# A change to a kernel

A Trainium2 kernel in raw Bass. Each change is traced through the code before it is run; then its result is given, and at the end why.

## The kernel

This version passes the check below. Parts that the changes do not touch are left out, as marked.

~~~python
import math
from contextlib import ExitStack
import concourse.bass as bass
from concourse import mybir
ALU = mybir.AluOpType
ACT = mybir.ActivationFunctionType
AX = mybir.AxisListType
F32 = mybir.dt.float32
F16 = mybir.dt.float16
BF16 = mybir.dt.bfloat16
P = 128
LN_EPS = 1e-5
RMS_EPS = 1e-5
U_EPS = 1e-6
W_UP = 64.0
QKV_UP = 16.0
MASKED = -60000.0
EXP_SET = "natural_log_exp_and_others"
LAST, THIS, NEXT = -1, 0, 1
# ... lines 20 to 39 stand in the diff
     ("yt", 3, THIS), ("v", 0, 1, NEXT), ("gate", 0, NEXT), ("t", 0, NEXT), ("t", 1, NEXT)],
# ... lines 41 to 49 stand in the diff
     ("qk", 1, 3, NEXT), ("yt", 5, THIS), ("a", 6, NEXT), ("qkn", 1, 2, NEXT), ("qkn", 1, 3, NEXT)],
    [("s", 14, THIS), ("pl", 14, THIS), ("gl", 1, NEXT), ("pv", 13, THIS), ("a", 7, NEXT), ("gate", 1, NEXT)],
    [("s", 15, THIS), ("wp", 2, THIS), ("nm", 0, NEXT), ("yt", 6, THIS), ("pl", 15, THIS), ("t", 4, NEXT),
     ("t", 5, NEXT), ("pv", 14, THIS), ("t", 6, NEXT)],
]
BODY = sum(SLOTS, [])
PART = {
    "lead": [s for s in BODY if s[-1] == NEXT],
    "first": [s for s in BODY if s[-1] != LAST],
    "body": BODY,
    "final": [s for s in BODY if s[-1] != NEXT],
    "tail": [s for s in BODY if s[-1] == LAST],
}
# ... lines 63 to 73 stand in the diff
def macaron(nc: bass.Bass, x, Wq, Wk, Wv, Wproj, q_rms_w, k_rms_w, omega, u, W1, b1, W2, b2, scale, out):
    B, T, C = x.shape
    H, D = u.shape
    HD = H * D
    F = W1.shape[0]
    TB = T // P
    FB = F // P
# ... lines 81 to 86 stand in the diff
    assert units("body") % len(RING) == 0
    REGION = {0: (0, 512), 1: (512, 384), 3: (896, 128), 2: (1024, 256)}
    SCOLS = 1280
    SBANK = [((0,), 0, 512), ((1, 3), 512, 512), ((2,), 1024, 256)]
    with ExitStack() as ctx:
        def sb(name, shape, dt=F32):
            return ctx.enter_context(nc.sbuf_tensor(name, shape, dt))
        def sem(name):
            return ctx.enter_context(nc.semaphore(name))
        ps = ctx.enter_context(nc.psum_tensor("ps", [P, 8, 512], F32))
        Y_BANK = 3
        ident = sb("ident", [P, P])
        ident16 = sb("ident16", [P, P], F16)
        causal16 = sb("causal16", [P, P], F16)
# ... lines 101 to 107 stand in the diff
        wqkv_h = sb("wqkv_h", [P, 3 * HD], F16)
        wqkv_l = sb("wqkv_l", [P, 3 * HD], F16)
        wp_h = sb("wp_h", [P, NP, C], F16)
        wp_l = sb("wp_l", [P, NP, C], F16)
        wu = sb("wu", [P, H])
# ... lines 113 to 120 stand in the diff
        kw = sb("kw", [P, 1])
        qws = sb("qws", [P, 1])
        kws = sb("kws", [P, 1])
        om = sb("om", [P, H])
# ... lines 125 to 129 left out
        x_in = sb("x_in", [P, TB, C])
        x_1 = sb("x_1", [P, TB, C])
        x_att = sb("x_att", [P, TB, C])
        x_2 = sb("x_2", [P, TB, C])
        x_out = sb("x_out", [P, TB, C])
        NORMS = ("a", "att", "c")
        stats = {n: sb(f"stats_{n}", [P, TB, 6]) for n in NORMS}
        mv = {n: sb(f"mv_{n}", [P, TB, 2]) for n in NORMS}
        veps = {n: sb(f"veps_{n}", [P, TB]) for n in NORMS}
        lnv = {n: sb(f"lnv_{n}", [P, TB]) for n in NORMS}
        rstd = {n: sb(f"rstd_{n}", [P, TB]) for n in NORMS}
        z = {n: sb(f"z_{n}", [P, TB, C]) for n in ("a", "att")}
# ... lines 142 to 150 stand in the diff
        hid = sb("hid", [P, FB, T])
        hid_l = sb("hid_l", [P, FB, T], F16)
        sq = sb("sq", [P, 2, 2, 512])
        ss = sb("ss", [P, TB, 2 * HH])
        ssl = sb("ssl", [P, TB, 2 * HH])
        rs = sb("rs", [P, TB, 2 * HH])
        qkn = sb("qkn", [P, 2, HH // 2, TB * P])
        v_buf = sb("v_buf", [P, 2 * TB * H * (D + 1)], F16)
        v_hl = v_buf[:, :].rearrange("p (a t h n) -> p a t h n", a=2, t=TB, h=H)
        q1 = sb("q1", [P, H, T], F16)
        k1 = sb("k1", [P, H, T], F16)
        q2 = sb("q2", [P, H, T], F16)
        k2 = sb("k2", [P, H, T], F16)
# ... lines 164 to 169 left out
        gate = sb("gate", [P, TB, HH])
# ... lines 171 to 186 left out
        hid_h = hid[:, :, :].bitcast(BF16)[:, :, 1::2]
# ... lines 188 to 197 left out
        s_wffn = sem("s_wffn")
        s_wload = sem("s_wload")
        s_unit = sem("s_unit")
        s_const = sem("s_const")
        s_icol = sem("s_icol")
        s_rows16 = sem("s_rows16")
# ... lines 204 to 220 left out
        s_grow = sem("s_grow")
        s_mrow = sem("s_mrow")
        s_var = {n: sem(f"s_var_{n}") for n in NORMS}
        s_lnv = {n: sem(f"s_lnv_{n}") for n in NORMS}
# ... lines 225 to 230 stand in the diff
        s_sq = sem("s_sq")
        s_sqsum = sem("s_sqsum")
        s_ssl = sem("s_ssl")
        s_rs = sem("s_rs")
# ... lines 235 to 249 left out
        def row_of(a):
            return a.rearrange("(o n) -> o n", o=1)
        class Part:
            def __init__(self, part, before, rounds=0):
                self.part, self.before, self.rounds = part, before, rounds
# ... lines 255 to 261 stand in the diff
            def bank(self, stage, i=0):
                return ps[:, RING[self.unit(stage, i)[0]], :]
            def room(self, eng, stage, i=0):
                r, uses = self.unit(stage, i)
                if not (isinstance(uses, int) and uses == 0):
                    eng.wait_ge(work_taken[r], uses)
            def full(self, eng, stage, i=0):
                r, uses = self.unit(stage, i)
                eng.wait_ge(work_full[r], uses + 1)
            def taken(self, eng, stage, i=0, then=None):
                r, uses = self.unit(stage, i)
                if then is None or self.unit(then)[0] != r:
                    eng.wait_ge(work_taken[r], uses + 1)
            def filled_by(self, ins, stage, i=0):
                ins.then_inc(work_full[self.unit(stage, i)[0]], 1)
            def taken_by(self, ins, stage, i=0):
                ins.then_inc(work_taken[self.unit(stage, i)[0]], 1)
        def run(eng, do, at_part=None):
            def stages(part, b):
                for s in PART[part.part]:
                    if s[0] in do:
                        do[s[0]](part, s, b + s[-1], *s[1:-1])
            n = units("lead")
            stages(Part("lead", 0), -1)
            stages(Part("first", n), 0)
            n += units("first")
            if at_part:
                at_part("body")
            with eng.Fori(1, B - 1) as b:
                stages(Part("body", n, (b - 1) * (units("body") // len(RING))), b)
            if at_part:
                at_part("final")
            n += (B - 2) * units("body")
            stages(Part("final", n), B - 1)
            stages(Part("tail", n + units("final")), B)
        @block.sync
        def _(sp):
            sp.dma_start(w1ld, W1.rearrange("(a p) n -> p a n", p=P)).then_inc(s_wffn, 16)
# ... lines 300 to 306 stand in the diff
                sp.dma_start(ub, row_of(u.rearrange("h d -> (h d)")).broadcast_to([P, HD])).then_inc(s_wload, 16)
                sp.dma_start(kwb[:, :], row_of(k_rms_w).broadcast_to([P, D])).then_inc(s_wload, 16)
                for i, w in enumerate((Wq, Wk, Wv)):
                    sp.dma_start(wld[:, i * HD:(i + 1) * HD], w).then_inc(s_wload, 16)
                sp.dma_start(wpl, Wproj.rearrange("(a p) n -> p a n", p=P)).then_inc(s_wload, 16)
                for n in range(2):
                    sp.dma_start(qw[n * D:(n + 1) * D, :], q_rms_w.rearrange("(p o) -> p o", o=1)).then_inc(s_unit, 16)
                    sp.dma_start(kw[n * D:(n + 1) * D, :], k_rms_w.rearrange("(p o) -> p o", o=1)).then_inc(s_unit, 16)
                sp.wait_ge(s_rows16, 1)
                sp.dma_start(q1[GROW:GROW + 4, :, :], rows16[0:4, :].unsqueeze(1).broadcast_to([4, H, T])).then_inc(s_rows, 16)
                sp.wait_ge(s_zeros, 1)
                sp.dma_start(k1[MROW:MROW + 1, :, :], rows16[4:5, :].unsqueeze(1).broadcast_to([1, H, T])).then_inc(s_rows, 16)
            def load_x(part, s, b, n):
                if n == "a":
                    if not (isinstance(b, int) and b == 0):
# ... lines 322 to 327 stand in the diff
                        sp.dma_start(dst[:, hf * HH + n:(hf + 1) * HH:2, :],
                                     qkn16[n * D:(n + 1) * D, j, :, lo * T:(lo + 1) * T]).then_inc(done, 16)
                sp.wait_ge(s_hi, b * H + (hf + 1) * HH)
                place(q1[0:D, :, :], 0, 0, s_grow)
                place(k1[0:D, :, :], 1, 0, s_grow)
                part.taken(sp, ("gr", *s[1:]))
                for r in range(4):
                    sp.dma_start(k1[GROW + r:GROW + r + 1, hf * HH:(hf + 1) * HH, :],
# ... lines 336 to 338 left out
                part.taken(sp, ("t", 4 * hf + 3, s[-1]), 1)
                place(q2[D:P, :, :], 0, 1, s_dup)
                place(k2[0:D, :, :], 1, 1, s_dup)
            def max_rows(part, s, b, hf):
                part.taken(sp, s)
                sp.dma_start(q1[MROW:MROW + 1, hf * HH:(hf + 1) * HH, :], nmt[:, :]).then_inc(s_mrow, 16)
            def rows_and_parts(part, s, b, hf):
                gate_rows(part, ("gr", *s[1:]), b, hf)
# ... lines 347 to 357 stand in the diff
            g = nc.gpsimd
            g.memset(ident[:, :], 0.0).then_inc(s_const, 1)
# ... lines 360 to 366 stand in the diff
                   allow_small_or_imprecise_dtypes=True).then_inc(s_icol, 1)
            for t, n in ((rms_eps, RMS_EPS), (half, 0.5)):
                g.memset(t[:, :], n).then_inc(s_const, 1)
# ... lines 370 to 376 stand in the diff
            g.affine_select(out=causal16[:, :], in_=causal16[:, :], compare_op=ALU.is_ge, fill=MASKED, base=0,
# ... lines 378 to 388 stand in the diff
            def gate_weights(part, s, b):
                u3 = ub.rearrange("p (h n) -> p h n", h=H)
                uk3 = uk.rearrange("p (h n) -> p h n", h=H)
                k3 = wld[:, HD:2 * HD].rearrange("p (h n) -> p h n", h=H)
                pool.wait_ge(s_wload, 16 * 6)
                g.tensor_tensor(uk3, k3, u3, ALU.mult).then_inc(s_uk, 1)
                pool.wait_ge(s_uk, 1)
                g.tensor_tensor(uk3, uk3, kwb[:, :].unsqueeze(1).broadcast_to([P, H, D]), ALU.mult).then_inc(s_uk, 1)
# ... lines 397 to 399 left out
            def prepared(part, s, b):
                pool.wait_ge(s_prepared, 1)
            def exponentials_lo(part, s, b, h):
                n = b * H + h
                if not (isinstance(n, int) and n < 2):
                    pool.wait_ge(s_pv, n - 1)
                for j, (_, col, width) in enumerate(SBANK):
                    pool.wait_ge(s_exp, n * 3 + j + 1)
# ... lines 408 to 414 stand in the diff
            def hidden_lo(part, s, b, n):
                for r in range(FB):
                    part.taken(pool, s, r)
                    g.tensor_tensor(hid_l[:, r, :], hid[:, r, :], hid_h[:, r, :], ALU.subtract).then_inc(s_hid_l[n], 1)
            def over_rms(part, s, b, hf, t):
                pool.wait_ge(s_rs, (b * 2 + hf) * TB + t + 1)
                for j in range(2):
                    qk = qkn[:, j, :, t * P:(t + 1) * P].rearrange("p i (h n) -> p i h n", n=D)
                    r = rs[:, t, j * HH:(j + 1) * HH].rearrange("p (i h) -> p i h", h=2)
                    g.tensor_tensor(qk, qk, r.unsqueeze(3).broadcast_to([P, HH // 2, 2, D]), ALU.mult).then_inc(s_qkn, 1)
            run(pool, {"weights": gate_weights, "prepare": length_of_u, "prepared": prepared, "pl": exponentials_lo,
                       "qkn": over_rms, "m": weights_lo, "h": hidden_lo})
        @block.scalar
        def _(act):
# ... lines 429 to 433 left out
            a.activation(om_n[:, :], om_e[:, :], ACT.Ln, bias=1.0).then_inc(s_oml, 1)
            act.wait_ge(s_setup, 1)
            def attention_weights(part, s, b):
                act.wait_ge(s_wload, 16 * 6)
                a.activation(wqkv_h[:, :], wld, ACT.Copy, scale=QKV_UP).then_inc(s_whi, 1)
                a.activation(wp_h[:, :, :], wpl, ACT.Copy, scale=W_UP).then_inc(s_whi, 1)
# ... lines 440 to 451 stand in the diff
                    part.full(act, s, r)
# ... lines 453 to 462 stand in the diff
                    act.wait_ge(s_grow, g * 128)
                    act.wait_ge(s_dup, g * 128)
                blk = g * TB + t
                for j in range(2):
                    part.full(act, s, j)
                    if not (isinstance(blk, int) and blk < 2):
                        act.wait_ge(s_sqsum, (blk - 2) * 2 + j + 1)
                    a.activation(sq[:, t % 2, j, :], part.bank(s, j), ACT.Square).then_inc(s_sq, 1)
                    part.taken_by(a.activation(qkn[:, j, :, t * P:(t + 1) * P],
                                               part.bank(s, j).rearrange("p (i n) -> p i n", n=P), ACT.Copy), s, j)
            def inverse_rms(part, s, b, hf, t):
                blk = (b * 2 + hf) * TB + t
                act.wait_ge(s_sqsum, blk * 2 + 2)
                a.activation(ssl[:, t, :], ss[:, t, :], ACT.Ln, bias=rms_eps[:, :],
                             scale=1.0 / (D * QKV_UP * QKV_UP)).then_inc(s_ssl, 1)
                act.wait_ge(s_ssl, blk + 1)
                a.activation(rs[:, t, :], ssl[:, t, :], ACT.Exp, scale=-0.5).then_inc(s_rs, 1)
            def inverse_root(part, s, b, n):
# ... lines 481 to 483 left out
                a.activation(rstd[n][:, :], lnv[n][:, :], ACT.Exp, scale=-0.5).then_inc(s_rstd[n], 1)
            def gate_softplus(part, s, b, hf):
# ... lines 486 to 488 left out
                a.activation(lgl[:, :, :], lge[:, :, :], ACT.Ln, bias=1.0).then_inc(s_lgl, 1)
            def hi_parts(part, s, b, p):
                for j, w in enumerate((qws, kws)):
                    part.full(act, s, j)
                    a.activation(qkn16[:, j, p % 4, 0:T], part.bank(s, j), ACT.Identity, scale=w[:, :]).then_inc(s_hi, 1)
            def v_hi(part, s, b, j, t):
                part.full(act, s)
                a.activation(v_hl[:, 0, t, j * HH:(j + 1) * HH, 0:D], part.bank(s).rearrange("p (h n) -> p h n", n=D),
                             ACT.Copy).then_inc(s_v_h, 1)
            def exponentials(part, s, b, h):
                n = b * H + h
                if not (isinstance(n, int) and n < 2):
                    act.wait_ge(s_pv, n - 1)
                for j, (_, col, width) in enumerate(SBANK):
                    if not (isinstance(n, int) and n < 2):
                        act.wait_ge(s_pt_l, (n - 2) * 3 + j + 1)
                    act.wait_ge(s_s_ps, n * 3 + j + 1)
                    c = slice(col, col + width)
                    a.activation(pt[:, h % 2, c], ps[:, j, 0:width], ACT.Exp).then_inc(s_exp, 1)
            def y_hi(part, s, b, p):
# ... lines 509 to 520 stand in the diff
                pe.transpose(ps[:, 1, r * P:(r + 1) * P], w2ld[:, r * P:(r + 1) * P], ident[:, :]).then_inc(s_w12_ps, 1)
            pe.wait_ge(s_setup, 1)
            def prepared(part, s, b):
                pe.wait_ge(s_prepared, 1)
                pe.wait_ge(s_rows, 32)
            def product(dst, ah, al, bh, bl, first=True, last=True):
                pe.matmul(dst, ah, bh, start=first, stop=False)
                pe.matmul(dst, ah, bl, start=False, stop=False)
                return pe.matmul(dst, al, bh, start=False, stop=last)
            def turn(part, s, src):
                part.room(pe, s)
                for t in range(TB):
# ... lines 533 to 575 stand in the diff
                for j in range(2):
                    w = slice(j * HD + hf * 512, j * HD + hf * 512 + 512)
                    c = slice(t * P, (t + 1) * P)
                    part.room(pe, s, j)
                    part.filled_by(product(part.bank(s, j), zt_h["att"][:, c], zt_l["att"][:, c], wqkv_h[:, w],
                                           wqkv_l[:, w]), s, j)
            def project_v(part, s, b, j, t):
                w = slice(2 * HD + j * 512, 2 * HD + j * 512 + 512)
                c = slice(t * P, (t + 1) * P)
                part.room(pe, s)
                part.filled_by(product(part.bank(s), zt_h["att"][:, c], zt_l["att"][:, c], wqkv_h[:, w], wqkv_l[:, w]), s)
            def gate_logits(part, s, b, hf):
                w = slice(hf * HH, (hf + 1) * HH)
                part.room(pe, s)
                for t in range(TB):
                    c = slice(t * P, (t + 1) * P)
                    mm = product(part.bank(s)[:, t * HH:(t + 1) * HH], zt_h["att"][:, c], zt_l["att"][:, c], wu_h[:, w],
                                 wu_l[:, w])
                part.filled_by(mm, s)
            def gate_rows(part, s, b, hf):
                pe.wait_ge(s_gt, b * 2 + hf + 1)
                part.room(pe, s)
                for t in range(TB):
                    mm = pe.transpose(part.bank(s)[0:4 * HH, :].bitcast(F16)[:, t * P:(t + 1) * P],
                                      gt[:, t, :, :].rearrange("p r h -> p (r h)"), ident16[:, :])
                part.filled_by(mm, s)
            def turn_heads(part, s, b, p):
                pe.wait_ge(s_qkn, (b * 2 + p // 4 + 1) * TB * 2)
                for j in range(2):
                    part.room(pe, s, j)
                    for t in range(TB):
                        mm = pe.transpose(part.bank(s, j)[:, t * P:(t + 1) * P],
                                          qkn[:, j, p % 4, t * P:(t + 1) * P], ident[:, :])
                    part.filled_by(mm, s, j)
            def max_scores(part, s, b, h):
                pe.wait_ge(s_grow, (b * 2 + h // HH + 1) * 128)
                for i, blocks in enumerate(((3,), (2, 0), (1,))):
                    part.room(pe, s, i)
                    for ib in blocks:
                        keys = (ib + 1) * P
                        col = 384 if len(blocks) == 2 and ib == 0 else 0
                        dst = part.bank(s, i)[:, col:col + keys]
                        pe.matmul(dst, q1[0:MROW, h, ib * P:keys], k1[0:MROW, h, 0:keys], start=True, stop=False)
                        mm = pe.matmul(dst[:, ib * P:keys], ident16[:, :], causal16[:, :], start=False, stop=True)
                    part.filled_by(mm, s, i)
            def turn_max(part, s, b, hf):
                part.taken(pe, ("a", hf * HH + HH - 1, s[-1]), 2, then=s)
                part.room(pe, s)
                for t in range(TB):
                    mm = pe.transpose(part.bank(s)[0:HH, :].bitcast(F16)[:, t * P:(t + 1) * P],
                                      negm[:, t, hf * HH:(hf + 1) * HH], ident16[:, :])
                part.filled_by(mm, s)
            def scores(part, s, b, h):
# ... lines 629 to 632 left out
                for j, (blocks, first, _) in enumerate(SBANK):
                    if not (isinstance(n, int) and n == 0):
                        pe.wait_ge(s_exp, (n - 1) * 3 + j + 1)
                    for kb in blocks:
                        col, width = REGION[kb]
                        dst = ps[:, j, col - first:col - first + width]
# ... lines 639 to 641 left out
                        mm = pe.matmul(dst[:, 0:P], ident16[:, :], causal_t16[:, :], start=False, stop=True)
                    mm.then_inc(s_s_ps, 1)
            def weighted(part, s, b, h):
# ... lines 645 to 652 left out
                for ib in range(TB):
                    dst = ps[:, Y_BANK, ib * (D + 1):(ib + 1) * (D + 1)]
                    for kb in range(ib + 1):
                        col = REGION[kb][0] + (ib - kb) * P
                        c = slice(col, col + P)
                        mm = product(dst, pt_h[:, h % 2, c], pt_l[:, h % 2, c], v_hl[:, 0, kb, h, :], v_hl[:, 1, kb, h, :],
                                     kb == 0, kb == ib)
                mm.then_inc(s_pv, 1)
            def turn_y(part, s, b, p):
                pe.wait_ge(s_y, b * H + 2 * p + 2)
                turn(part, s, lambda t: ytok[:, p % 2, t, :])
            def project_out(part, s, b, i):
                part.taken(pe, ("yt", 2 * i + 1, s[-1]), then=s)
                part.room(pe, s)
                for t in range(TB):
                    c = slice(t * P, (t + 1) * P)
                    for n in range(2):
# ... lines 670 to 678 stand in the diff
        def _(dve):
            d = nc.vector
            steps = {"n": 0, "start": None}
            PER_ITERATION = 16
            def link(ins, rounds=0):
                steps["n"] += 1
                ins.then_inc(dve_step, 1)
                dve.wait_ge(dve_step, rounds * PER_ITERATION + steps["n"])
# ... lines 687 to 689 left out
                else:
                    assert steps["n"] - steps["start"] == PER_ITERATION, steps
                    steps["n"] = steps["start"] + (B - 2) * PER_ITERATION
# ... lines 693 to 702 stand in the diff
            dve.wait_ge(s_w12_ps, 2 * FB)
            d.tensor_scalar(w1s[:, :], ps[:, 0, :], W_UP, None, ALU.mult)
            d.tensor_scalar(w2s[:, :], ps[:, 1, :], W_UP, None, ALU.mult).then_inc(s_setup, 1)
            dve.wait_ge(s_setup, 1)
# ... lines 707 to 713 stand in the diff
                link(d.tensor_tensor(usq, ub, ub, ALU.mult))
                d.tensor_reduce(om_n[:, :], usq.rearrange("p (h n) -> p h n", h=H), AX.X, ALU.add).then_inc(s_usq, 1)
                dve.wait_ge(s_whi, 1)
                d.scalar_tensor_tensor(wqkv_l[:, :], wld, QKV_UP, wqkv_h[:, :], ALU.mult, ALU.subtract)
                dve.wait_ge(s_whi, 2)
                d.scalar_tensor_tensor(wp_l[:, :, :], wpl, W_UP, wp_h[:, :, :], ALU.mult, ALU.subtract)
                d.tensor_scalar(qws[:, :], qw[:, :], 1.0 / (math.sqrt(D) * QKV_UP), None, ALU.mult)
                d.tensor_scalar(kws[:, :], kw[:, :], 1.0 / QKV_UP, None, ALU.mult)
                dve.wait_ge(s_uk, 2)
                d.tensor_reduce(wu[:, :], uk.rearrange("p (h n) -> p h n", h=H), AX.X, ALU.add)
                dve.wait_ge(s_unorm, 1)
                link(d.tensor_scalar(un[:, :], un[:, :], U_EPS, None, ALU.max))
                link(d.reciprocal(un[:, :], un[:, :]))
                link(d.scalar_tensor_tensor(wu[:, :], wu[:, :], W_UP / math.sqrt(D), un[:, :], ALU.mult, ALU.mult))
                link(d.tensor_copy(wu_h[:, :], wu[:, :]))
# ... lines 729 to 732 left out
            def statistics(part, s, b, n):
                src = {"a": x_in, "att": x_1, "c": x_2}[n]
# ... lines 735 to 737 left out
                for t in range(TB):
                    ins = d.bn_stats(stats[n][:, t, :], src[:, t, :])
                link(ins, r)
                d.memset(veps[n][:, :], LN_EPS)
                for t in range(TB):
                    ins = d.bn_aggr(mv[n][:, t, :], stats[n][:, t, :])
                link(ins, r)
                d.tensor_tensor(veps[n][:, :], mv[n][:, :, 1], veps[n][:, :], ALU.add).then_inc(s_var[n], 1)
            def rounds(b, s):
                return 0 if isinstance(b, int) else b - s[-1] - 1
            def normalize(part, s, b, n):
                src = {"a": x_in, "att": x_1, "c": x_2}[n]
                dve.wait_ge(s_rstd[n], b + 1)
                for t in range(TB):
# ... lines 752 to 787 stand in the diff
                part.taken_by(d.scalar_tensor_tensor(dst[:, :, :].rearrange("p t c -> p (t c)"), part.bank(s),
                                                     1.0 / (W_UP * QKV_UP), src[:, :, :].rearrange("p t c -> p (t c)"),
                                                     ALU.mult, ALU.add), s)
                part.taken(dve, s)
            def square_sums(part, s, b, hf, t):
                blk = (b * 2 + hf) * TB + t
                for j in range(2):
                    dve.wait_ge(s_sq, blk * 2 + j + 1)
                    d.tensor_reduce(ss[:, t, j * HH:(j + 1) * HH], sq[:, t % 2, j, :].rearrange("p (h n) -> p h n", n=D), AX.X,
                                    ALU.add).then_inc(s_sqsum, 1)
            def take_logits(part, s, b, hf):
                r = rounds(b, s)
                part.full(dve, s)
# ... lines 801 to 806 left out
            def gates(part, s, b, hf):
# ... lines 808 to 817 left out
                d.tensor_tensor(gt[:, :, 3, :], jgate[:, :, :], gt[:, :, 2, :], ALU.subtract).then_inc(s_gt, 1)
# ... lines 819 to 830 left out
            def maxima(part, s, b, h):
                for i, blocks in enumerate(((3,), (2, 0), (1,))):
                    part.full(dve, s, i)
                    for ib in blocks:
                        col = 384 if len(blocks) == 2 and ib == 0 else 0
                        ins = d.tensor_reduce(negm[:, ib, h:h + 1], part.bank(s, i)[:, col:col + (ib + 1) * P], AX.X, ALU.max,
# ... lines 837 to 844 left out
            def over_sums(part, s, b, h):
# ... lines 846 to 850 left out
                d.tensor_tensor(ytok[:, (h // 2) % 2, :, (h % 2) * D:(h % 2 + 1) * D], y[:, :, 0:D],
                                rden[:, :].unsqueeze(2).broadcast_to([P, TB, D]), ALU.mult).then_inc(s_y, 1)
            def v_lo(part, s, b, j, t):
                part.full(dve, s)
                dve.wait_ge(s_v_h, (b * 2 + j) * TB + t + 1)
                hs = slice(j * HH, (j + 1) * HH)
                part.taken_by(d.tensor_tensor(v_hl[:, 1, t, hs, 0:D], part.bank(s).rearrange("p (h n) -> p h n", n=D),
                                              v_hl[:, 0, t, hs, 0:D], ALU.subtract), s)
            def y_lo(part, s, b, p):
# ... lines 860 to 868 stand in the diff
        "L0_attn_omega", "L0_attn_u", "L0_ffn_W1", "L0_ffn_b1", "L0_ffn_W2", "L0_ffn_b2", "L0_ffn_scale"]
def kernel(**inputs):
    import numpy as np
# ... lines 872 to 885 left out
~~~

## The check

Each version is built for the chip and then run in the instruction-level simulator with its race detector on. The run must end, and the outputs must be finite and agree with the reference within bounds. A version can fail by a data race, a semaphore race, a deadlock, NaN or inf, wrong values, a read of memory that it has not written, or a refusal by the build. The simulator fills memory that was never written with NaN and refuses most reads of bytes that still belong to an earlier tile. The race detector takes semaphore waits and drains, with what follows from them, as order. Queue order serves between TensorE's matmuls and transposes, except in the row-tile case below; on another engine it does not order a compute instruction's write after an earlier compute instruction's read, whatever the distance. It also counts as data races, when nothing orders them, two engines on one PSUM bank and 32-partition quadrant, reads included; two matmuls from different row tiles of one tiling mode into one bank and quadrant; and two Pool instructions in which different Q7 cores both read or both write the same 16 partitions, the cores being counted from each operand's start partition. A wait on an engine's compute instruction covers its earlier compute instructions. Most reads of SBUF or PSUM bytes last written under another tensor's name are refused, padding included.

## Change 1, to the kernel above

~~~diff
--- before.py
+++ after.py
@@ -20,20 +20,21 @@
 SLOTS = [
     [("s", 0, THIS), ("ln1", "a", NEXT), ("pl", 0, THIS), ("gr", 1, THIS), ("pv", 15, LAST), ("ln2", "a", NEXT),
      ("t", 7, THIS), ("v", 1, 0, THIS)],
-    [("s", 1, THIS), ("pl", 1, THIS), ("pv", 0, THIS), ("sel", "a", NEXT), ("v", 1, 1, THIS), ("v", 1, 2, THIS),
+    [("s", 1, THIS), ("pl", 1, THIS), ("pv", 0, THIS), ("zt", "a", NEXT), ("v", 1, 1, THIS), ("v", 1, 2, THIS),
      ("v", 1, 3, THIS)],
-    [("s", 2, THIS), ("pl", 2, THIS), ("rows", 1, THIS), ("m", "a", NEXT), ("pv", 1, THIS), ("zt", "a", NEXT),
+    [("s", 2, THIS), ("pl", 2, THIS), ("rows", 1, THIS), ("m", "a", NEXT), ("pv", 1, THIS),
      ("yt", 7, LAST)],
     [("s", 3, THIS), ("pl", 3, THIS), ("a", 8, THIS), ("pv", 2, THIS), ("a", 9, THIS), ("h", "a", NEXT),
      ("wp", 3, LAST)],
-    [("s", 4, THIS), ("pl", 4, THIS), ("a", 10, THIS), ("pv", 3, THIS), ("out", "a", NEXT), ("ln1", "c", LAST),
+    [("s", 4, THIS), ("pl", 4, THIS), ("a", 10, THIS), ("pv", 3, THIS), ("ln1", "c", LAST),
      ("a", 11, THIS), ("yt", 0, THIS), ("yt", 1, THIS)],
-    [("s", 5, THIS), ("pl", 5, THIS), ("a", 12, THIS), ("wp", 0, THIS), ("back", "a", NEXT), ("pv", 4, THIS),
+    [("s", 5, THIS), ("pl", 5, THIS), ("a", 12, THIS), ("wp", 0, THIS), ("out", "a", NEXT), ("pv", 4, THIS),
+     ("add", "a", NEXT),
      ("ln1", "att", NEXT), ("a", 13, THIS)],
     [("s", 6, THIS), ("pl", 6, THIS), ("ln2", "att", NEXT), ("a", 14, THIS), ("pv", 5, THIS),
      ("zt", "att", NEXT)],
     [("s", 7, THIS), ("pl", 7, THIS), ("a", 15, THIS), ("ln2", "c", LAST), ("qk", 0, 0, NEXT), ("nm", 1, THIS),
-     ("qk", 0, 1, NEXT), ("sel", "c", LAST), ("qkn", 0, 0, NEXT), ("qk", 0, 2, NEXT), ("pv", 6, THIS),
+     ("qk", 0, 1, NEXT), ("qkn", 0, 0, NEXT), ("qk", 0, 2, NEXT), ("pv", 6, THIS),
      ("qkn", 0, 1, NEXT), ("qk", 0, 3, NEXT), ("yt", 2, THIS), ("qkn", 0, 2, NEXT), ("zt", "c", LAST),
      ("qkn", 0, 3, NEXT)],
     [("s", 8, THIS), ("pl", 8, THIS), ("pv", 7, THIS), ("gl", 0, NEXT), ("m", "c", LAST), ("v", 0, 0, NEXT),
@@ -41,9 +42,9 @@
     [("s", 9, THIS), ("pl", 9, THIS), ("gr", 0, NEXT), ("pv", 8, THIS), ("t", 2, NEXT), ("t", 3, NEXT),
      ("h", "c", LAST), ("v", 0, 2, NEXT), ("v", 0, 3, NEXT)],
     [("s", 10, THIS), ("pl", 10, THIS), ("wp", 1, THIS), ("pv", 9, THIS), ("out", "c", LAST), ("rows", 0, NEXT),
-     ("a", 0, NEXT)],
+     ("a", 0, NEXT), ("add", "c", LAST)],
     [("s", 11, THIS), ("pl", 11, THIS), ("a", 1, NEXT), ("pv", 10, THIS), ("a", 2, NEXT)],
-    [("s", 12, THIS), ("pl", 12, THIS), ("a", 3, NEXT), ("qk", 1, 0, NEXT), ("back", "c", LAST),
+    [("s", 12, THIS), ("pl", 12, THIS), ("a", 3, NEXT), ("qk", 1, 0, NEXT),
      ("qk", 1, 1, NEXT), ("yt", 4, THIS), ("pv", 11, THIS), ("qk", 1, 2, NEXT), ("qkn", 1, 0, NEXT),
      ("a", 4, NEXT)],
     [("s", 13, THIS), ("pl", 13, THIS), ("qkn", 1, 1, NEXT), ("pv", 12, THIS), ("a", 5, NEXT),
@@ -63,11 +64,14 @@
 PART["lead"].insert(PART["lead"].index(("m", "a", NEXT)), ("weights", NEXT))
 PART["lead"].insert(PART["lead"].index(("h", "a", NEXT)) + 1, ("prepare", NEXT))
 PART["lead"].insert(PART["lead"].index(("qk", 0, 0, NEXT)), ("prepared", NEXT))
-UNITS = {"zt": 2, "sel": 2, "m": 2, "h": 4, "out": 1, "back": 1, "qk": 2, "gl": 1, "gr": 1, "t": 2, "a": 3, "nm": 1, "v": 1,
-         "yt": 1, "wp": 1}
+UNITS = {"h": 4, "out": 1, "qk": 2, "gl": 1, "gr": 1, "t": 2, "a": 3, "nm": 1, "v": 1, "yt": 1, "wp": 1}
 RING = (4, 5, 6, 7)
+def units_of(s):
+    if s[0] == "zt":
+        return 2 if s[1] == "att" else 1
+    return UNITS.get(s[0], 0)
 def units(part):
-    return sum(UNITS.get(s[0], 0) for s in PART[part])
+    return sum(units_of(s) for s in PART[part])
 def slopes_of(heads):
     start = 2.0 ** (-2.0 ** (-(math.log2(heads) - 3)))
     return [start * start ** i for i in range(heads)]
@@ -81,6 +85,8 @@
     NP = H // 2
     HH = H // 2
     RPT = P // FB
+    LO_ROW = 32
+    FIRST = 1
     GROW = 64
     MROW = 96
     assert C == P and T == 512 and F == 512 and D == 64 and H == 16 and B >= 3
@@ -101,7 +107,6 @@
         causal_t16 = sb("causal_t16", [P, P], F16)
         rms_eps = sb("rms_eps", [P, 1])
         half = sb("half", [P, H])
-        sel = sb("sel", [P, 4, P])
         jcol = sb("jcol", [P, TB])
         w1s = sb("w1s", [P, F])
         w2s = sb("w2s", [P, F])
@@ -113,8 +118,10 @@
         wu_h = sb("wu_h", [P, H], F16)
         wu_l = sb("wu_l", [P, H], F16)
         b1c = sb("b1c", [P, FB])
-        b2c = sb("b2c", [P, 1])
-        b2half = sb("b2half", [P, 1])
+        b2ld = sb("b2ld", [LO_ROW + 1, C])
+        b2cut = sb("b2cut", [LO_ROW + 1, C], F16)
+        b2rows = sb("b2rows", [LO_ROW + 1, TB, C], F16)
+        ones = sb("ones", [LO_ROW + 1, P], F16)
         sc = sb("sc", [P, 1])
         sc_up = sb("sc_up", [P, 1])
         qw = sb("qw", [P, 1])
@@ -142,9 +149,8 @@
         zt_h = {n: sb(f"zt_h_{n}", [P, T], F16) for n in ("a", "att")}
         zt_l = {n: sb(f"zt_l_{n}", [P, T], F16) for n in ("a", "att")}
         z["c"], zt_h["c"], zt_l["c"] = z["a"], zt_h["a"], zt_l["a"]
-        o_ffn = sb("o_ffn", [P, T])
-        od = sb("od", [P, 2, P])
-        ev = sb("ev", [P, 2, F])
+        ev = {n: sb(f"ev_{n}", [P, 2 * FB, C]) for n in ("a", "c")}
+        od = sb("od", [P, 2 * FB])
         weff = sb("weff", [P, 2, F])
         w2_h = sb("w2_h", [P, F], F16)
         w_l = sb("w_l", [P, 2, F], F16)
@@ -225,6 +231,9 @@
         s_rstd = {n: sem(f"s_rstd_{n}") for n in NORMS}
         s_z = {n: sem(f"s_z_{n}") for n in NORMS}
         s_zt_h = {n: sem(f"s_zt_h_{n}") for n in NORMS}
+        s_ev = {n: sem(f"s_ev_{n}") for n in ("a", "c")}
+        s_od = {n: sem(f"s_od_{n}") for n in ("a", "c")}
+        s_weff = {n: sem(f"s_weff_{n}") for n in ("a", "c")}
         s_w2_h = {n: sem(f"s_w2_h_{n}") for n in ("a", "c")}
         s_w_l = {n: sem(f"s_w_l_{n}") for n in ("a", "c")}
         s_hid_l = {n: sem(f"s_hid_l_{n}") for n in ("a", "c")}
@@ -255,7 +264,7 @@
                 self.at, n = {}, 0
                 for s in PART[part]:
                     self.at[s] = n
-                    n += UNITS.get(s[0], 0)
+                    n += units_of(s)
             def unit(self, stage, i=0):
                 n = self.before + self.at[stage] + i
                 return n % len(RING), n // len(RING) + self.rounds
@@ -300,7 +309,8 @@
             sp.dma_start(w2ld, W2).then_inc(s_wffn, 16)
             sp.dma_start(b1c[:, :], b1.rearrange("(a p) -> p a", p=P),
                          allow_slow_non_contiguous=True).then_inc(s_wffn, 16)
-            sp.dma_start(b2c[:, :], b2.rearrange("(p o) -> p o", o=1)).then_inc(s_wffn, 16)
+            for row in (0, LO_ROW):
+                sp.dma_start(b2ld[row:row + 1, :], row_of(b2)).then_inc(s_wffn, 16)
             sp.dma_start(sc[:, :], row_of(scale).broadcast_to([P, 1])).then_inc(s_wffn, 16)
             sp.dma_start(om[:, :], row_of(omega).broadcast_to([P, H])).then_inc(s_wffn, 16)
             def load_weights(part, s, b):
@@ -322,6 +332,13 @@
                         sp.wait_ge(s_var["att"], b)
                     sp.dma_start(x_in[:, :, :], x[b].rearrange("(t p) c -> p t c", p=P) if isinstance(b, int) else
                                  x[bass.ds(b, 1)].rearrange("o (t p) c -> p (o t) c", p=P)).then_inc(s_x, 16)
+            def spread_even_tokens(part, s, b, n):
+                if n == "att":
+                    return
+                sp.wait_ge(s_z[n], b * TB + 1)
+                for r in range(2 * FB):
+                    row = FIRST + 2 * r
+                    sp.dma_start(ev[n][:, r, :], z[n][row:row + 1, 0, :].unsqueeze(1).broadcast_to([1, P, C])).then_inc(s_ev[n], 16)
             def place_operands(part, s, b, hf):
                 def place(dst, j, lo, done):
                     for n in range(2):
@@ -347,11 +364,11 @@
                 copy_parts(part, s, b, hf)
             def store(part, s, b, n):
                 if n == "c":
-                    part.taken(sp, s)
+                    part.taken(sp, ("out", *s[1:]))
                     sp.dma_start(out[b].rearrange("(t p) c -> p t c", p=P) if isinstance(b, int) else
                                  out[bass.ds(b, 1)].rearrange("o (t p) c -> p (o t) c", p=P),
                                  x_out[:, :, :]).then_inc(s_out, 16)
-            run(sp, {"weights": load_weights, "ln1": load_x, "rows": place_operands, "nm": max_rows, "back": store})
+            run(sp, {"weights": load_weights, "ln1": load_x, "ln2": spread_even_tokens, "rows": place_operands, "nm": max_rows, "add": store})
             sp.wait_ge(s_out, 16 * B)
         @block.gpsimd
         def _(pool):
@@ -360,7 +377,6 @@
             g.memset(ident16[:, :], 0.0).then_inc(s_const, 1)
             g.memset(causal16[:, :], 0.0).then_inc(s_const, 1)
             g.memset(causal_t16[:, :], 0.0).then_inc(s_const, 1)
-            g.memset(sel[:, :, :], 0.0).then_inc(s_const, 1)
             g.iota(jcol[:, :], [[P, TB]], base=-(T // 2), channel_multiplier=1,
                    allow_small_or_imprecise_dtypes=True).then_inc(s_const, 1)
             g.iota(icol, [[-1, T]], base=T // 2, channel_multiplier=0,
@@ -370,7 +386,7 @@
             for h, s in enumerate(slopes_of(H)):
                 last = g.memset(slopes[:, h:h + 1], s)
             last.then_inc(s_const, 1)
-            pool.wait_ge(s_const, 5)
+            pool.wait_ge(s_const, 4)
             for m in (ident, ident16):
                 g.affine_select(out=m[:, :], in_=m[:, :], compare_op=ALU.not_equal, fill=1.0, base=0,
                                 pattern=[[-1, P]], channel_multiplier=1).then_inc(s_const, 1)
@@ -378,11 +394,7 @@
                             pattern=[[-1, P]], channel_multiplier=1).then_inc(s_const, 1)
             g.affine_select(out=causal_t16[:, :], in_=causal_t16[:, :], compare_op=ALU.is_ge, fill=MASKED, base=0,
                             pattern=[[1, P]], channel_multiplier=-1).then_inc(s_const, 1)
-            for n, first in enumerate((2, 10, 1, 9)):
-                s = sel[:, n, :].rearrange("p (r e) -> p r e", r=FB)
-                g.affine_select(out=s, in_=s, compare_op=ALU.not_equal, fill=1.0, base=-first,
-                                pattern=[[-2, FB], [1000, RPT]], channel_multiplier=1).then_inc(s_const, 1)
-            pool.wait_ge(s_const, 17)
+            pool.wait_ge(s_const, 12)
             g.memset(k1[D:P, :, :], 0.0).then_inc(s_zeros, 1)
             pool.wait_ge(s_zeros, 1)
             pool.wait_ge(s_setup, 1)
@@ -408,7 +420,7 @@
                     c = slice(col, col + width)
                     g.tensor_tensor(pt_l[:, h % 2, c], pt[:, h % 2, c], pt_h[:, h % 2, c], ALU.subtract).then_inc(s_pt_l, 1)
             def weights_lo(part, s, b, n):
-                part.taken(pool, s, 0)
+                pool.wait_ge(s_weff[n], b * 2 + 1)
                 g.tensor_tensor(w_l[:, 0, :], weff[:, 0, :], w1_h, ALU.subtract).then_inc(s_w_l[n], 1)
                 pool.wait_ge(s_w2_h[n], b + 1)
                 g.tensor_tensor(w_l[:, 1, :], weff[:, 1, :], w2_h[:, :], ALU.subtract).then_inc(s_w_l[n], 1)
@@ -440,12 +452,13 @@
             def prepared(part, s, b):
                 act.wait_ge(s_prepared, 1)
             def zt_hi(part, s, b, n):
-                for i in range(2):
+                width = T // units_of(s)
+                for i in range(units_of(s)):
                     part.full(act, s, i)
-                    a.activation(zt_h[n][:, i * 2 * P:(i + 1) * 2 * P], part.bank(s, i)[:, 0:2 * P],
+                    a.activation(zt_h[n][:, i * width:(i + 1) * width], part.bank(s, i)[:, 0:width],
                                  ACT.Copy).then_inc(s_zt_h[n], 1)
             def w2_hi(part, s, b, n):
-                part.taken(act, s, 1)
+                act.wait_ge(s_weff[n], b * 2 + 2)
                 a.activation(w2_h[:, :], weff[:, 1, :], ACT.Copy).then_inc(s_w2_h[n], 1)
             def gelu(part, s, b, n):
                 for r in range(FB):
@@ -453,10 +466,6 @@
                     part.taken_by(a.activation(hid[:, r, :], part.bank(s, r), ACT.Gelu, bias=b1c[:, r:r + 1],
                                                scale=1.0 / W_UP), s, r)
                 act.preload_act_table_set(EXP_SET)
-            def ffn_out(part, s, b, n):
-                part.full(act, s)
-                part.taken_by(a.activation(o_ffn[:, :], part.bank(s), ACT.Identity, bias=b2half[:, :],
-                                           scale=0.5 / W_UP), s)
             def take_qk(part, s, b, hf, t):
                 g = b * 2 + hf
                 if t == 0 and not (isinstance(g, int) and g == 0):
@@ -509,12 +518,12 @@
                 part.full(act, s)
                 a.activation(y_h[:, p % 2, :], part.bank(s), ACT.Copy).then_inc(s_y_h, 1)
             run(act, {"weights": attention_weights, "prepared": prepared, "ln1": inverse_root, "qkn": inverse_rms, "zt":
-                      zt_hi, "m": w2_hi, "h": gelu, "out": ffn_out, "qk": take_qk, "gate": gate_softplus, "t": hi_parts,
+                      zt_hi, "m": w2_hi, "h": gelu, "qk": take_qk, "gate": gate_softplus, "t": hi_parts,
                       "v": v_hi, "s": exponentials, "yt": y_hi})
         @block.tensor
         def _(pe):
-            pe.wait_ge(s_const, 17)
-            pe.wait_ge(s_wffn, 16 * 6)
+            pe.wait_ge(s_const, 12)
+            pe.wait_ge(s_wffn, 16 * 7)
             for r in range(FB):
                 pe.transpose(ps[:, 0, r * P:(r + 1) * P], w1ld[:, r, :], ident[:, :]).then_inc(s_w12_ps, 1)
             for r in range(FB):
@@ -533,43 +542,31 @@
                     mm = pe.transpose(part.bank(s)[:, t * P:(t + 1) * P], src(t), ident[:, :])
                 part.filled_by(mm, s)
             def zt(part, s, b, n):
-                for i in range(2):
-                    pe.wait_ge(s_z[n], b * TB + 2 * i + 2)
+                blocks = TB // units_of(s)
+                for i in range(units_of(s)):
+                    pe.wait_ge(s_z[n], b * TB + (i + 1) * blocks)
                     part.room(pe, s, i)
-                    for t in range(2):
-                        mm = pe.transpose(part.bank(s, i)[:, t * P:(t + 1) * P], z[n][:, 2 * i + t, :], ident[:, :])
+                    for t in range(blocks):
+                        mm = pe.transpose(part.bank(s, i)[:, t * P:(t + 1) * P], z[n][:, blocks * i + t, :], ident[:, :])
                     part.filled_by(mm, s, i)
-            def adapter_vectors(part, s, b, n):
-                pe.wait_ge(s_z[n], b * TB + 1)
-                for i in range(2):
-                    part.room(pe, s, i)
-                    for f in range(2):
-                        mm = pe.matmul(part.bank(s, i)[:, f * P:(f + 1) * P], sel[:, 2 * i + f, :], z[n][:, 0, :],
-                                       start=True, stop=True)
-                    part.filled_by(mm, s, i)
-            def adapter_blocks(part, s, b, n):
-                for i in range(2):
-                    part.taken(pe, ("sel", *s[1:]), i, then=s)
-                for i in range(2):
-                    part.room(pe, s, i)
-                    part.filled_by(pe.matmul(part.bank(s, i), od[:, i, :], ev[:, i, :], start=True, stop=True), s, i)
             def hidden(part, s, b, n):
                 pe.wait_ge(s_w_l[n], (b + 1) * 2)
-                part.taken(pe, ("zt", *s[1:]), 1, then=s)
+                part.taken(pe, ("zt", *s[1:]), 0, then=s)
                 for r in range(FB):
                     c = slice(r * P, (r + 1) * P)
                     part.room(pe, s, r)
                     part.filled_by(product(part.bank(s, r), w1_h[:, c], w_l[:, 0, c], zt_h[n][:, :], zt_l[n][:, :]), s, r)
             def ffn_out(part, s, b, n):
                 part.room(pe, s)
+                pe.matmul(part.bank(s), ones[:, :], b2rows[:, :, :].rearrange("p t c -> p (t c)"), start=True, stop=False)
                 for r in range(FB):
                     pe.wait_ge(s_hid_l[n], b * FB + r + 1)
-                    c = slice(r * P, (r + 1) * P)
-                    mm = product(part.bank(s), w2_h[:, c], w_l[:, 1, c], hid_h[:, r, :], hid_l[:, r, :], r == 0, r == FB - 1)
+                    w = slice(r * P, (r + 1) * P)
+                    for t in range(TB):
+                        c = slice(t * P, (t + 1) * P)
+                        mm = product(part.bank(s)[:, c], hid_h[:, r, c], hid_l[:, r, c], w2_h[:, w], w_l[:, 1, w], False,
+                                     r == FB - 1 and t == TB - 1)
                 part.filled_by(mm, s)
-            def ffn_back(part, s, b, n):
-                part.taken(pe, ("out", *s[1:]), then=s)
-                turn(part, s, lambda t: o_ffn[:, t * P:(t + 1) * P])
             def project_qk(part, s, b, hf, t):
                 if (hf, t) == (0, 0):
                     part.taken(pe, ("zt", "att", s[-1]), 1, then=s)
@@ -670,9 +667,7 @@
                         mm = product(part.bank(s)[:, c], y_h[:, n, c], y_l[:, n, c], wp_h[:, 2 * i + n, :],
                                      wp_l[:, 2 * i + n, :], n == 0, n == 1)
                 part.filled_by(mm, s)
-            run(pe, {"prepared": prepared, "zt": zt, "sel": adapter_vectors, "m": adapter_blocks, "h": hidden, "out":
-                     ffn_out, "back": ffn_back,
-                     "qk": project_qk, "v": project_v, "gl": gate_logits, "gr": gate_rows,
+            run(pe, {"prepared": prepared, "zt": zt, "h": hidden, "out": ffn_out, "qk": project_qk, "v": project_v, "gl": gate_logits, "gr": gate_rows,
                      "t": turn_heads, "a": max_scores, "nm": turn_max, "s": scores, "pv": weighted, "yt": turn_y,
                      "wp": project_out})
         @block.vector
@@ -693,10 +688,16 @@
             link(d.memset(rows16[0:5, :], 1.0))
             dve.wait_ge(s_icol, 1)
             d.tensor_copy(rows16[0:2, :], icol[0:2, :])
-            d.memset(ev[:, :, :], 0.0)
+            d.memset(ones[:, :], 1.0)
+            d.memset(b2rows[:, :, :], 0.0)
             d.memset(q1[D:P, :, :], 0.0).then_inc(s_rows16, 1)
-            dve.wait_ge(s_wffn, 16 * 6)
-            d.tensor_scalar(b2half[:, :], b2c[:, :], 0.5, None, ALU.mult)
+            dve.wait_ge(s_wffn, 16 * 7)
+            dve.wait_ge(s_rows16, 1)
+            top, low = slice(0, 1), slice(LO_ROW, LO_ROW + 1)
+            d.tensor_scalar(b2rows[top, :, :], b2ld[top, :].unsqueeze(1).broadcast_to([1, TB, C]), W_UP, None, ALU.mult)
+            link(d.tensor_scalar(b2cut[low, :], b2ld[low, :], W_UP, None, ALU.mult))
+            d.scalar_tensor_tensor(b2rows[low, :, :], b2ld[low, :].unsqueeze(1).broadcast_to([1, TB, C]), W_UP,
+                                   b2cut[low, :].unsqueeze(1).broadcast_to([1, TB, C]), ALU.mult, ALU.subtract)
             d.tensor_scalar(sc_up[:, :], sc[:, :], W_UP, None, ALU.mult)
             link(d.tensor_scalar(om_e[:, :], om[:, :], -1.0, None, ALU.mult))
             d.tensor_tensor(om_n[:, :], om[:, :], om_e[:, :], ALU.min).then_inc(s_omn, 1)
@@ -707,7 +708,7 @@
             def attention_weights(part, s, b):
                 dve.wait_ge(s_oml, 2)
                 link(d.scalar_tensor_tensor(om[:, :], om[:, :], 0.0, om_n[:, :], ALU.max, ALU.add))
-                dve.wait_ge(s_const, 17)
+                dve.wait_ge(s_const, 12)
                 link(d.tensor_tensor(om[:, :], om[:, :], slopes[:, :], ALU.mult))
                 dve.wait_ge(s_wload, 16 * 6)
                 dve.wait_ge(s_unit, 64)
@@ -752,36 +753,37 @@
                     d.tensor_scalar(z[n][:, t, :], src[:, t, :], mv[n][:, t, 0:1], rstd[n][:, t:t + 1], ALU.subtract,
                                     ALU.mult).then_inc(s_z[n], 1)
             def zt_lo(part, s, b, n):
-                for i in range(2):
-                    c = slice(i * 2 * P, (i + 1) * 2 * P)
+                width = T // units_of(s)
+                for i in range(units_of(s)):
+                    c = slice(i * width, (i + 1) * width)
                     part.full(dve, s, i)
-                    dve.wait_ge(s_zt_h[n], b * 2 + i + 1)
-                    part.taken_by(d.tensor_tensor(zt_l[n][:, c], part.bank(s, i)[:, 0:2 * P], zt_h[n][:, c], ALU.subtract), s, i)
-            def adapter_factors(part, s, b, n):
-                part.full(dve, s, 0)
-                part.taken_by(d.tensor_copy(od[:, :, :].rearrange("p a n -> p (a n)"), part.bank(s, 0)[:, 0:2 * P]), s, 0)
-                part.full(dve, s, 1)
+                    dve.wait_ge(s_zt_h[n], b * units_of(s) + i + 1)
+                    if n != "att":
+                        odd = part.bank(s, i)[:, FIRST + 1:FIRST + 1 + 4 * FB].rearrange("p (r two) -> p r two", two=2)[:, :, 0]
+                        d.tensor_scalar(od[:, :], odd, sc_up[:, :], None, ALU.mult).then_inc(s_od[n], 1)
+                    part.taken_by(d.tensor_tensor(zt_l[n][:, c], part.bank(s, i)[:, 0:width], zt_h[n][:, c], ALU.subtract), s, i)
+            def adapted_weights(part, s, b, n):
+                dve.wait_ge(s_od[n], b + 1)
+                dve.wait_ge(s_ev[n], (b + 1) * 16 * 2 * FB)
                 for r in range(FB):
-                    rows = slice(r * RPT, (r + 1) * RPT)
-                    d.tensor_copy(ev[rows, 0, r * P:(r + 1) * P], part.bank(s, 1)[rows, 0:P])
-                    dst = ev[rows, 1, :].rearrange("p (k r q) -> p k r q", k=FB, r=FB)[:, :, r, :]
-                    ins = d.tensor_copy(dst, part.bank(s, 1)[rows, P:2 * P].rearrange("p (q k) -> p k q", k=FB))
-                part.taken_by(ins, s, 1)
-            def adapted_weights(part, s, b, n):
-                for i, w in enumerate((w1s, w2s)):
-                    part.full(dve, s, i)
-                    part.taken_by(d.scalar_tensor_tensor(weff[:, i, :], part.bank(s, i), sc_up[:, :], w[:, :], ALU.mult,
-                                                         ALU.add), s, i)
+                    c = slice(r * C, (r + 1) * C)
+                    ins = d.scalar_tensor_tensor(weff[:, 0, c], ev[n][:, r, :], od[:, r:r + 1], w1s[:, c], ALU.mult, ALU.add)
+                ins.then_inc(s_weff[n], 1)
+                for r in range(FB):
+                    def part_of(w):
+                        return w.rearrange("p (k r q) -> p k r q", k=FB, r=FB)[:, :, r, :]
+                    ins = d.scalar_tensor_tensor(part_of(weff[:, 1, :]), ev[n][:, FB + r, :].rearrange("p (q k) -> p k q", k=FB),
+                                                 od[:, FB + r:FB + r + 1], part_of(w2s[:, :]), ALU.mult, ALU.add)
+                ins.then_inc(s_weff[n], 1)
             def add_ffn(part, s, b, n):
                 src, dst = {"a": (x_in, x_1), "c": (x_2, x_out)}[n]
+                out = ("out", *s[1:])
                 if n == "c" and not (isinstance(b, int) and b == 0):
                     dve.wait_ge(s_out, 16 * b)
-                add(part, s, src, dst)
-            def add(part, s, src, dst):
-                part.full(dve, s)
-                part.taken_by(d.tensor_tensor(dst[:, :, :].rearrange("p t c -> p (t c)"), part.bank(s),
-                                              src[:, :, :].rearrange("p t c -> p (t c)"), ALU.add), s)
-                part.taken(dve, s)
+                part.full(dve, out)
+                part.taken_by(d.scalar_tensor_tensor(dst[:, :, :].rearrange("p t c -> p (t c)"), part.bank(out), 0.5 / W_UP,
+                                                     src[:, :, :].rearrange("p t c -> p (t c)"), ALU.mult, ALU.add), out)
+                part.taken(dve, out)
             def add_attention(part, s, b, i):
                 src, dst = x_1 if i == 0 else x_att, x_2 if i == NP // 2 - 1 else x_att
                 part.full(dve, s)
@@ -860,9 +862,8 @@
                 part.full(dve, s)
                 dve.wait_ge(s_y_h, b * NP + p + 1)
                 part.taken_by(d.tensor_tensor(y_l[:, p % 2, :], part.bank(s), y_h[:, p % 2, :], ALU.subtract), s)
-            run(dve, {"prepare": attention_weights, "ln1": statistics, "ln2": normalize, "zt": zt_lo, "sel":
-                      adapter_factors, "m": adapted_weights,
-                      "back": add_ffn, "wp": add_attention, "qk": square_sums,
+            run(dve, {"prepare": attention_weights, "ln1": statistics, "ln2": normalize, "zt": zt_lo,
+                      "m": adapted_weights, "add": add_ffn, "wp": add_attention, "qk": square_sums,
                       "gl": take_logits, "gate": gates, "gr": take_gate_rows, "t": lo_parts, "a": maxima,
                       "nm": take_max_rows, "pv": over_sums, "v": v_lo, "yt": y_lo}, at_part)
 _INS = ["L0_attn_x", "L0_attn_Wq", "L0_attn_Wk", "L0_attn_Wv", "L0_attn_Wproj", "L0_attn_q_rms_w", "L0_attn_k_rms_w",
~~~

### Trace

1. The hunks in order.
- SLOTS: "sel" and "back" leave; "zt" a moves to slot 1, "out" a to slot 5; "add" a (slot 5) and "add" c (slot 10) are new.
- Units: "zt" a/c takes 1 unit, "m" takes 0.
- Buffers: `sel`, `o_ffn`, `b2c` and `b2half` go; `b2ld`, `b2cut`, `b2rows` and `ones` come; `ev` becomes two buffers and `od` is [P, 8].
- Semaphores: `s_ev`, `s_od`, `s_weff`.
- SP: two b2 loads, the `ev` broadcasts, the store moved to "add".
- Pool: constant counts 17 to 12; `weights_lo` waits on `s_weff`.
- ACT: zt width, `w2_hi` wait, `ffn_out` gone.
- PE: zt, hidden, and `ffn_out` with tokens as output rows and a bias matmul.
- DVE: setup of b2, `od` in `zt_lo`, `adapted_weights`, `add_ffn`.

2. Ring count. Old FFN and zt units per body: zt 6, sel 4, m 4, h 8, out 2, back 2, so 26. New: zt 1+1+2, h 8, out 2, so 14. The difference is 12, a multiple of 4, so the `len(RING)` assertion still holds. "add" looks up `("out", *s[1:])`, which has the same offset and hence is in the same part. The DVE count `PER_ITERATION` 16 is untouched: no removed or added body function calls `link`.

3. Constants. Pool now increments `s_const` for four memsets, the jcol iota, rms_eps, half and slopes: 8. Then come two ident and two causal selects: 12. `wait_ge(s_const, 4)` covers the four memsets edited in place. `s_wffn`: w1, w2, b1c, b2 twice, sc, om make 7, and both printed waits say 16 * 7.

4. Are the selected tokens the same? Old `sel` had ones only where p = first + 2r, e = 0: multipliers from tokens 2,4,6,8 and 10..16, and rows from 1,3,5,7 and 9..15. New `ev` rows are 1 + 2r for r = 0..7: 1..15. The `odd` slice is columns 2:18 taken by twos: 2..16. For W1, weff[m, r*128+c] = z[1+2r, c] * od[m, r] + w1s, as the old block product gave. For W2, r = 0 uses `ev` index 4 (token 9) and od 4 (token 10), with the same (q k) to (k, q) order. The scale `sc_up` is folded into od. Values match.

5. `ev` DMA. Source [1, 128, 128] with a repeated middle dim, destination [128, 128]; each has 16384 elements, and the destination's partitions lie in dim 0. A repeated source is allowed by the Trainium skill's DMA page. The printed `max_rows` DMA already pairs [1, 8, T] with [8, T]. Semaphore: 8 DMAs of 16 give 128 per batch; DVE waits (b+1)*128, so b=0 needs 128 and b=1 needs 256, a full count each time.

6. Can the next `ev` write hit a DVE read still going? SP waits `s_z[n] >= b*TB + 1`; for batch 1 that is 5, an increment made by DVE in normalize, after batch 0's `adapted_weights`. That wait covers earlier DVE work. Can normalize c overwrite z (shared with a) while the DMA reads it? DVE has waited `s_ev["a"]` in slot 2, before slot 7. Both close.

7. `od` is shared by a and c, and DVE order alone does not order a write after a read. Zt c waits `part.full`, set by PE transposes. PE earlier ran hidden a, which waits `s_w_l >= (b+1)*2`. Pool's second increment follows `s_w2_h`, and ACT gave that after `s_weff >= b*2 + 2`. So the adapted reads have finished. The same chain runs from h c (slot 9) to zt a (next slot 1). It covers the `weff` rewrite too, and PE's earlier out (slot 5 before zt c, slot 10 before the next zt a) protects `w_l` and `w2_h`.

8. Bank sharing in zt. ACT reads the bank for `zt_h`; DVE's `odd` read stands after `dve.wait_ge(s_zt_h[n], b * units_of(s) + i + 1)`, so the two reads do not meet. One bank holds 4*128 = 512 fp32 columns. Hidden waits for zt unit 0, the only one; DVE's taken mark follows ACT's copy.

9. Bias rows. DVE memsets `ones` and `b2rows`, then q1 with `s_rows16`, and waits for it, so the row writes at partitions 0 and 32 follow the memset. `b2cut` is linked before it is read. Reads touch only rows 0 and 32 of `b2ld`, both loaded. All operands of the low op start at partition 32. PE reads 33 rows, all written; `s_setup` comes later on DVE and covers them.

10. `ffn_out`. The bias matmul covers 128 x 512 with start=True, setting every bit; all products then use start=False. hid_h[f, token] stationary and w2_h[f, c] moving give out[token, c], the layout of x. The total is 64*(b2 + ffn), and `0.5 / W_UP` restores half. Does it matter that only the last t gets stop? The Trainium skill's PSUM page says last_mm has no observable effect, and `max_scores` already stops only a subset of columns. Is K = 33 beside K = 128 a row-tile clash? The named conflict needs different row tiles of one tiling mode; both operands start at partition 0, and a 128-row matmul is the whole array, so they are not two tiles of one mode.

11. Order of x. `wp` 0 reads x_1 and waits for its own take before add a writes x_1. Add a waits `part.taken(dve, out)` before ln1 att reads. Add c waits `s_out` before rewriting x_out; SP stores after the out unit is taken.

12. Deadlock. SP meets ln2 a in slot 0, needing only DVE's normalize, whose inputs were issued earlier; `ev` is issued before DVE's m a in slot 2. In slot 7 SP waits for z c ahead of nm 1, and DVE has ln2 c ahead of nm too. In slot 10, out c plus a 0 fill four units; DVE drains a 0, then add c, before a 1 needs that ring. SP's rows 0 precede add c. In the tail, ln2, zt, m, h, out, add stay in order.

13. Space: old sel, ev, od and o_ffn held 9 KiB; the new buffers hold about 10 KiB, small growth. New operands are SBUF or one PSUM input per DVE op, so legal.

14. No fault was found. The riskiest new access is the `od` rewrite after DVE's own scalar reads, closed by `pe.wait_ge(s_w_l[n], (b + 1) * 2)` ahead of the zt transposes. Residual doubt lies in the 33-row bias matmul and the broadcast DMA's shape. The forecast is a pass.

Verdict before the run: it passes the check (chance of passing: 77 in 100).

### Result

The version passed the check. It also gave the right result on a Trainium2 chip.

## Why change 1 passed

A near version failed with a data race:

~~~text
RaceCondition: Single-core race (core 0)
WRITE(b2rows) without proper synchronization with prior op WRITE(b2rows) which is DVE instruction #4, but this WRITE is only synchronized with DVE instructions through #1.
Prior Instruction I-7394 : DVE Memset out=[dt.uint32@b2rows_set:[[256, 33], [1, 256]]] mode=Const constant=0 
[cut]
~~~

From that version to this one (the hunks that bear on the fault; 5 others are left out):

~~~diff
--- before.py
+++ after.py
@@ -694,4 +693,5 @@
             d.memset(q1[D:P, :, :], 0.0).then_inc(s_rows16, 1)
             dve.wait_ge(s_wffn, 16 * 7)
+            dve.wait_ge(s_rows16, 1)
             top, low = slice(0, 1), slice(LO_ROW, LO_ROW + 1)
             d.tensor_scalar(b2rows[top, :, :], b2ld[top, :].unsqueeze(1).broadcast_to([1, TB, C]), W_UP, None, ALU.mult)
~~~

The place most easily broken is the setup of `b2rows`. DVE first zeroes the whole tensor with `d.memset(b2rows[:, :, :], 0.0)`, then writes W_UP times b2 into row 0 and a remainder into row `LO_ROW`. These are overlapping writes on one engine. The increment on `d.memset(q1[D:P, :, :], 0.0).then_inc(s_rows16, 1)` comes after the zeroing, and `dve.wait_ge(s_rows16, 1)` stands before both row writes. By the check's rule, a wait on an engine's compute instruction covers its earlier compute instructions, so the zeroing is ordered first.

The near version lacked exactly that wait. Its message names the prior op as a DVE Memset of `b2rows`, 33 partitions by 256 uint32 (4 × 128 fp16 values are 1024 bytes). That memset is DVE instruction #4, while the later write was synchronized only through #1, likely the linked `rows16` memset. The intervening wait on `s_wffn` concerns DMAs and says nothing about DVE's memset. The later write is not named in the printed part; it is likely `d.tensor_scalar(b2rows[top, :, :], ...)`. The deciding rule comes from the message and the check: queue order on DVE did not count as synchronization between these two writes. The near version on a chip: not run.

The trace in hindsight. The forecast was right. Step 9 decided it: it placed the row writes after the memset through `s_rows16`, the order missing in the near version. The recounts agree: 26 and 14 ring units, 12 constants, 7 loads, 128 per batch on `s_ev`, 9216 bytes against 10272. Step 5's "[8, T]" for `nmt` rests on a left-out shape. Step 14 ranked the `od` rewrite as the riskiest access; the near run points instead to `b2rows`, which step 9 had closed. The pass settles both doubts of step 14 for this version, the 33-row matmul and the broadcast DMA, in the simulator; the separate right result on the chip supports them there.

To carry over. When a change zeroes a whole tensor and then overwrites some of its rows on DVE, check that a wait on the zeroing or on a later DVE compute instruction, or an explicit drain, stands before the row writes; here the wait on the DMA semaphore `s_wffn` in between does not order them.
